# A change to a kernel

A Trainium2 kernel in raw Bass for eight cores. Each change is traced through the code before it is run; then its result is given, and at the end why.

## The inputs

From the reference program:

~~~python
kernel_name = 'mk_prb_d1_jaxref_1024_7e1069'
~~~

The reference program's inputs, by name, type and shape, before any split over the cores:

~~~text
L0_attn_x: float32 [32, 2048, 1024]
L0_attn_Wq: float32 [1024, 1024]
L0_attn_Wk: float32 [1024, 1024]
L0_attn_Wv: float32 [1024, 1024]
L0_attn_Wo: float32 [1024, 1024]
L0_attn_bo: float32 [1024]
L0_ffn_G1_R: float32 [1, 32, 4, 32]
L0_ffn_G2_R: float32 [4, 16, 1, 16]
L0_ffn_G1_I: float32 [1, 32, 4, 32]
L0_ffn_G2_I: float32 [4, 16, 1, 16]
L0_ffn_bias_real: float32 [512]
L0_ffn_bias_imag: float32 [512]
~~~

## The kernel

This version passes the check below. Parts that the changes do not touch are left out, as marked.

~~~python
import contextlib
import numpy as np
import ml_dtypes
import concourse.bass as bass
import concourse.mybir as mybir
from concourse.bass_utils import run_bass_kernel_spmd
F32 = mybir.dt.float32
BF16 = mybir.dt.bfloat16
AF = mybir.ActivationFunctionType
ALU = mybir.AluOpType
BF16NP = ml_dtypes.bfloat16
E = 1024
CH = 128
MC = 4
MAC = CH * MC
EPS = 1e-5
N_CORES = 8
NX = 4
NR = 3
FIRST_SLOT = -15
AHEAD = 8
def _consts():
    s = np.arange(128)[:, None]
    t = np.arange(128)[None, :]
    return {"c_const": np.concatenate([s <= t, s == t], axis=1).astype(BF16NP)}
def build(n_seq, L):
    nc = bass.Bass("TRN2", target_bir_lowering=False)
    CPS = L // CH
    NCH = n_seq * CPS
    NQ = 16 * (NCH // MC)
    x_d = nc.dram_tensor("x", [n_seq, L, E], F32, kind="ExternalInput").ap()
    y_d = nc.dram_tensor("y", [n_seq, L, E], F32, kind="ExternalOutput").ap()
    wk_d = nc.dram_tensor("wk", [8, 128, 8, 128], F32, kind="ExternalInput").ap()
    wq_d = nc.dram_tensor("wq", [8, 128, 8, 128], F32, kind="ExternalInput").ap()
    wv_d = nc.dram_tensor("wv", [2, 128, 8, 512], F32, kind="ExternalInput").ap()
    wo_d = nc.dram_tensor("wo", [2, 128, 8, 512], F32, kind="ExternalInput").ap()
    bo_d = nc.dram_tensor("bo", [E], F32, kind="ExternalInput").ap()
    bf_d = nc.dram_tensor("bf", [E], F32, kind="ExternalInput").ap()
    g1_d = nc.dram_tensor("g1", [128, 1024], F32, kind="ExternalInput").ap()
    g2_d = nc.dram_tensor("g2", [128, 128], F32, kind="ExternalInput").ap()
    const_d = nc.dram_tensor("c_const", [128, 256], BF16, kind="ExternalInput").ap()
    stack = contextlib.ExitStack()
    def sb(name, shape, dt):
        return stack.enter_context(nc.sbuf_tensor(name, shape, dt))
    def ps(name, shape, dt):
        return stack.enter_context(nc.psum_tensor(name, shape, dt))
    def sem(name):
        return stack.enter_context(nc.semaphore(name))
    with stack:
        wk = sb("wk_sb", [128, 8, 8, 128], BF16)
        wq = sb("wq_sb", [128, 8, 8, 128], BF16)
        wv = sb("wv_sb", [128, 2, 8, 512], BF16)
        wo = sb("wo_sb", [128, 2, 8, 512], BF16)
        mR = sb("mR", [128, 4, 512], BF16)
        mD = sb("mD", [128, 4, 512], BF16)
        mP = sb("mP", [128, 4, 512], BF16)
        xd = [sb(f"xd{i}", [128, 4, 128], BF16) for i in range(2)]
        xln = [sb(f"xln{i}", [128, E], F32) for i in range(NX)]
        res = [sb(f"res{i}", [128, E], F32) for i in range(NR)]
        bias = sb("bias", [128, E], F32)
        xn = [sb(f"xn{i}", [128, E], BF16) for i in range(2)]
        xfm = [sb(f"xfm{i}", [128, 8, MAC], BF16) for i in range(3)]
# ... lines 63 to 68 left out
        att = [sb(f"att{i}", [128, E], BF16) for i in range(2)]
# ... lines 70 to 81 left out
        G = [ps(f"G{i}", [128, 512], F32) for i in range(3)]
        K1 = ps("K1", [128, 512], F32)
        T = K1[:, :].bitcast(BF16)
        C = ps("C", [128, 1024], F32)
        S = ps("S", [128, 1024], F32)
        tabA = afm[:, :, :, :].rearrange("p q i t -> p (q i t)").bitcast(F32)
        tabB = xd[0][:, :, :].rearrange("p i t -> p (i t)").bitcast(F32)[:, 0:128]
        lent = xfm[2][:, :, :].rearrange("p i t -> p (i t)").bitcast(F32)
        prod, totR, totI, prod_v = lent[:, 0:512], lent[:, 512:1024], lent[:, 1024:1536], lent[:, 1536:2048]
        totI_v = [res[2][:, 0:512], res[2][:, 512:1024]]
        bf_tmp = res[1]
        l_const = sem("l_const")
        l_bias = sem("l_bias")
        l_tab = sem("l_tab")
        l_wk = [sem(f"l_wk{i}") for i in range(8)]
        l_wq = [sem(f"l_wq{i}") for i in range(4)]
        l_wv = [sem(f"l_wv{i}") for i in range(2)]
        l_wo = [sem(f"l_wo{i}") for i in range(2)]
        l_x = [sem(f"l_x{i}") for i in range(NX)]
# ... lines 101 to 105 left out
        p_xT, p_qk, p_v, p_sc = sem("p_xT"), sem("p_qk"), sem("p_v"), sem("p_sc")
        p_num, p_sd, p_out, p_k = sem("p_num"), sem("p_sd"), sem("p_out"), sem("p_k")
        d_set, d_bn, d_agg, d_nmr = sem("d_set"), sem("d_bn"), sem("d_agg"), sem("d_nmr")
        d_mat = sem("d_mat")
        d_min, d_phi, d_mask = sem("d_min"), sem("d_phi"), sem("d_mask")
        d_den, d_rec, d_att, d_k, d_fin = sem("d_den"), sem("d_rec"), sem("d_att"), sem("d_k"), sem("d_fin")
        a_ln, a_rstd, a_xn, a_exp = sem("a_ln"), sem("a_rstd"), sem("a_xn"), sem("a_exp")
        a_v, a_sh, a_warm, a_xfm = sem("a_v"), sem("a_sh"), sem("a_warm"), sem("a_xfm")
        g_bias, g_mul, g_sum, g_m, g_res = sem("g_bias"), sem("g_mul"), sem("g_sum"), sem("g_m"), sem("g_res")
        g_xd = sem("g_xd")
        slots = range(FIRST_SLOT, NCH + 1)
        def is_chunk(c):
            return 0 <= c < NCH
        def is_first(c):
            return c % CPS == 0
        def group0(s):
            return 4 * (s + 9) if s < -1 else 4 * (s + 5)
        def has_groups(s):
            return (-9 <= s < -1) or (s >= 3 and group0(s) < NQ)
        def last_bank(s):
            return G[0] if is_chunk(s - 1) else G[2]
        def stat_chunk(s):
            return s + 15 if s + 15 < AHEAD else s + 10 if s + 10 >= AHEAD else -1
        def norm_chunk(s):
            return s + 14 if s + 14 < AHEAD else s + 10 if s + 10 >= AHEAD else -1
        def heads66(t):
            return t[:, :].rearrange("p (h w) -> p h w", w=66)
        def sc_pos(h):
            return 8 * (h // 8) + 4 * (h % 2) + (h % 8) // 2
        def cols(c):
            return slice(CH * (c % MC), CH * (c % MC) + CH)
        def nth(c):
            return 16 * (c // 2 + 1)
        def nth_x(c):
            return nth(c - AHEAD)
        def rows(c):
            return c // CPS, slice((c % CPS) * CH, (c % CPS) * CH + CH)
        with nc.Block() as block:
            @block.gpsimd
            def _(gp):
                for i in range(2):
                    gp.dma_start(wk[:, i, :, :], wk_d[i]).then_inc(l_wk[i], 16)
                gp.wait_ge(l_tab, 2 * 16)
                for i in range(2, 8):
                    gp.dma_start(wk[:, i, :, :], wk_d[i]).then_inc(l_wk[i], 16)
                n_mul = n_sum = 0
                for p0 in range(4):
                    for i, total in enumerate((totR, totI) if p0 < 2 else (totR,)):
                        for c in range(4):
                            o = 512 * i + 128 * p0 + 32 * c
                            a = tabA[:, o:o + 32].rearrange("p (b o) -> p b o", o=1).broadcast_to((128, 32, 16))
                            o = 64 * i + 16 * c
                            b = tabB[:, o:o + 16].rearrange("p (o e) -> p o e", o=1).broadcast_to((128, 32, 16))
                            dst = total if c == 0 else prod
                            if n_sum > 0:
                                gp.wait_ge(g_sum, n_sum)
                            gp.tensor_tensor(dst.rearrange("p (b e) -> p b e", e=16), a, b, ALU.mult
                                             ).then_inc(g_mul, 1)
                            n_mul += 1
                            if c > 0:
                                gp.wait_ge(g_mul, n_mul)
                                gp.tensor_tensor(total, total, prod, ALU.add).then_inc(g_sum, 1)
                                n_sum += 1
                        if (p0, i) == (0, 0):
                            for q in range(4):
                                gp.dma_start(wq[:, 2 * q:2 * q + 2, :, :],
                                             wq_d[2 * q:2 * q + 2].rearrange("i p k f -> p i k f")).then_inc(l_wq[q], 16)
                        if (p0, i) == (0, 1):
                            for h in range(2):
                                gp.dma_start(wv[:, h, :, :], wv_d[h]).then_inc(l_wv[h], 16)
                        if (p0, i) == (1, 0):
                            for h in range(2):
                                gp.dma_start(wo[:, h, :, :], wo_d[h]).then_inc(l_wo[h], 16)
                    gp.wait_ge(g_sum, n_sum)
                    if p0 >= 2:
                        gp.wait_ge(d_mat, 7 * (p0 - 1))
                    im = totI if p0 < 2 else totI_v[p0 - 2]
                    gp.tensor_copy(mR[:, p0, :], totR).then_inc(g_m, 1)
                    gp.tensor_tensor(mD[:, p0, :], totR, im, ALU.subtract).then_inc(g_m, 1)
                    gp.tensor_tensor(mP[:, p0, :], totR, im, ALU.add).then_inc(g_m, 1)
                    gp.wait_ge(g_m, 3 * p0 + 3)
                    if p0 == 2:
                        gp.wait_ge(l_bias, 32)
                        gp.tensor_tensor(bias[:, :], bias[:, :], bf_tmp[:, :], ALU.add).then_inc(g_bias, 1)
                gp.wait_ge(g_bias, 1)
                for b in range(NCH):
                    if b < AHEAD:
                        gp.wait_ge(a_xfm, b + 1)
                    else:
                        gp.wait_ge(l_xT[b % 2], nth_x(b))
                    if b >= 2:
                        gp.wait_ge(p_k, b - 1)
                    f = xfm[(b // MC) % 3]
                    gp.tensor_tensor(xd[b % 2][:, :, :], f[:, 0:4, cols(b)], f[:, 4:8, cols(b)], ALU.subtract
                                     ).then_inc(g_xd, 1)
                    gp.wait_ge(l_r[b % NR], 16 * (b // NR + 1))
                    gp.tensor_tensor(res[b % NR][:, :], res[b % NR][:, :], bias[:, :], ALU.add).then_inc(g_res, 1)
            @block.sync
            def _(sp):
                def load_x(k):
                    q, r = rows(k)
                    sp.dma_start(xln[k % NX][:, :], x_d[q, r, :]).then_inc(l_x[k % NX], 16)
                def load_res(b):
                    q, r = rows(b)
                    sp.dma_start(res[b % NR][:, :], x_d[q, r, :]).then_inc(l_r[b % NR], 16)
                sp.dma_start(const[:, :], const_d).then_inc(l_const, 16)
                load_x(0)
                sp.dma_start(tabA, g1_d).then_inc(l_tab, 16)
                sp.dma_start(tabB, g2_d).then_inc(l_tab, 16)
                for k in range(1, NX):
                    load_x(k)
                for s in range(FIRST_SLOT, NCH + 2):
                    b = s - 1
                    if is_chunk(b):
                        sp.wait_ge(d_att, 2 * b + 2)
                        if b == 0:
                            sp.wait_ge(g_m, 12)
                        if b >= 2:
                            sp.wait_ge(p_out, 2 * (b - 2) + 2)
                        sp.dma_start_transpose(afm[:, b % 2, :, :], att[b % 2][:, :]).then_inc(l_aT[b % 2], 16)
                    c = s + 1
                    if is_chunk(c):
                        if c % MC == 0:
                            sp.wait_ge(d_phi, 16 * (c // MC) + 8)
                        if c >= 2:
                            sp.wait_ge(p_sd, c - 1)
                        sp.dma_start_transpose(pk[c % 2][:, :].rearrange("p (i f) -> p i f", f=128),
                                               phk[(c // MC) % 2][:, c % MC, :, :]).then_inc(l_kT[c % 2], 16)
                    k = s + 13
                    if 0 <= k < AHEAD:
                        sp.wait_ge(a_xn, k + 1)
                        load_x(k + NX)
                    k = s + 9
                    if k >= AHEAD and is_chunk(k):
                        sp.wait_ge(a_xn, k + 1)
                        if k == AHEAD:
                            sp.wait_ge(g_m, 12)
                        if k >= 12:
                            sp.wait_ge(p_out, 2 * (k - 12) + 2)
                            sp.wait_ge(g_xd, k - 11)
                        sp.dma_start_transpose(xfm[(k // MC) % 3][:, :, cols(k)], xn[k % 2][:, :]
                                               ).then_inc(l_xT[k % 2], 16)
                        if is_chunk(k + NX):
                            load_x(k + NX)
                    if s == -5:
                        sp.dma_start(bias[:, :], bo_d.rearrange("(o k) -> o k", o=1).broadcast_to((128, E))
                                     ).then_inc(l_bias, 16)
                        sp.dma_start(bf_tmp[:, :], bf_d.rearrange("(o k) -> o k", o=1).broadcast_to((128, E))
                                     ).then_inc(l_bias, 16)
                    if is_chunk(s - 2):
                        q, r = rows(s - 2)
                        sp.wait_ge(d_fin, 2 * (s - 2) + 2)
                        sp.dma_start(y_d[q, r, :], res[(s - 2) % NR][:, :]).then_inc(l_st[(s - 2) % NR], 16)
                    b = s
                    if is_chunk(b):
# ... lines 261 to 267 left out
                for i in range(NR):
                    sp.wait_ge(l_st[i], 16 * len(range(i, NCH, NR)))
            @block.tensor
            def _(pe):
                def project(n, bank):
                    m, g = n // 16, n % 16
                    w = (wk, wq)[g // 8]
                    i = g % 8
                    if g == 0 and m < 2:
                        pe.wait_ge(a_xfm, 4 * m + 4)
                    elif g == 0:
                        pe.wait_ge(l_xT[0], nth_x(4 * m + 2))
                        pe.wait_ge(l_xT[1], nth_x(4 * m + 3))
                    if m == 0:
                        if g < 8:
                            pe.wait_ge(l_wk[i], 16)
                        else:
                            pe.wait_ge(l_wq[i // 2], 16)
                    for kc in range(8):
                        mm = pe.matmul(bank[:, :], w[:, i, kc, :], xfm[m % 3][:, kc, :],
                                       start=(kc == 0), stop=(kc == 7))
                    mm.then_inc(p_qk, 1)
                def values(c, h, bank):
                    if c == 0:
                        pe.wait_ge(l_wv[h], 16)
                    for kc in range(8):
                        mm = pe.matmul(bank[:, :], xfm[(c // MC) % 3][:, kc, cols(c)], wv[:, h, kc, :],
                                       start=(kc == 0), stop=(kc == 7))
                    mm.then_inc(p_v, 1)
                def outputs(b, h, bank):
                    if b == 0:
                        pe.wait_ge(g_m, 12)
                        pe.wait_ge(l_wo[h], 16)
                    f, m = xfm[(b // MC) % 3], (mD, mP)[h]
                    for kc in range(4):
                        pe.matmul(bank[:, :], f[:, (4, 0)[h] + kc, cols(b)], m[:, kc, :], start=(kc == 0), stop=False)
                    if h == 0:
                        pe.wait_ge(l_aT[b % 2], nth(b))
                    for ic in range(8):
                        mm = pe.matmul(bank[:, :], afm[:, b % 2, ic, :], wo[:, h, ic, :], start=False, stop=(ic == 7))
                    mm.then_inc(p_out, 1)
                def shared_product(b):
                    pe.wait_ge(g_xd, b + 1)
                    if b == 0:
                        pe.wait_ge(g_m, 12)
                        pe.wait_ge(a_xfm, AHEAD)
                    else:
                        pe.wait_ge(d_k, 2 * (b - 1) + 2)
                    for kc in range(4):
                        mm = pe.matmul(K1[:, :], xd[b % 2][:, kc, :], mR[:, kc, :], start=(kc == 0), stop=(kc == 3))
                    mm.then_inc(p_k, 1)
                def scores(c, h):
                    a = (c // MC) % 2
                    for j in range(4):
                        for odd in (0, 1):
                            hd = 8 * h + 2 * j + odd
                            lo = 64 * odd
                            mm = pe.matmul(C[:, 512 * odd + 128 * j:512 * odd + 128 * j + 128],
                                           phk[a][lo:lo + 64, c % MC, hd // 2, :],
                                           phq[a][lo:lo + 64, hd // 2, cols(c)], start=True, stop=True)
                    mm.then_inc(p_sc, 1)
# ... lines 329 to 353 left out
                def transposes(k):
                    pe.wait_ge(a_xn, k + 1)
                    if k == 0:
                        pe.wait_ge(l_const, 16)
                    else:
                        pe.wait_ge(a_xfm, k)
                    for i in range(8):
                        t = pe.transpose(T[:, 128 * i:128 * i + 128], xn[k % 2][:, 128 * i:128 * i + 128], ident)
                    t.then_inc(p_xT, 1)
                for s in slots:
                    n = group0(s)
                    new, now, old = s + 1, s, s - 1
                    if has_groups(s):
                        if s == 3:
                            pe.wait_ge(a_v, 2 * (new - 1) + 2)
                        elif s > 3:
                            pe.wait_ge(d_phi, n)
                        elif n >= 4:
                            pe.wait_ge(d_phi, n - 3)
                        project(n, G[0])
                    if is_chunk(new):
# ... lines 375 to 383 left out
                        elif new >= 1:
                            pe.wait_ge(a_v, 2 * (new - 1) + 1)
                        else:
                            pe.wait_ge(d_phi, 4 * AHEAD - 1)
                        values(new, 0, G[1])
                    if has_groups(s):
                        if old >= 1:
                            pe.wait_ge(d_fin, 2 * (old - 1) + 1)
                        elif n >= 4:
                            pe.wait_ge(d_phi, n)
                        project(n + 1, G[2])
                    if is_chunk(new):
                        pe.wait_ge(d_mask, 2 * new + 1)
                        scores(new, 1)
                    if is_chunk(now):
                        pe.wait_ge(l_kT[now % 2], nth(now))
                        pe.wait_ge(a_v, 2 * now + 2)
                        if now > 0:
                            pe.wait_ge(a_sh, 2 * now)
                        state(now)
                    if is_chunk(new):
                        if has_groups(s):
                            pe.wait_ge(d_phi, n + 1)
                        elif new >= 1:
                            pe.wait_ge(a_v, 2 * (new - 1) + 2)
                        else:
                            pe.wait_ge(d_phi, 4 * AHEAD - 3)
                        values(new, 1, G[0])
                    if has_groups(s):
# ... lines 413 to 431 left out
                    if is_chunk(old):
                        if has_groups(s):
                            pe.wait_ge(d_phi, n + 2)
                        elif old >= 1:
                            pe.wait_ge(d_fin, 2 * (old - 1) + 1)
                        else:
                            pe.wait_ge(d_phi, 4 * AHEAD)
                        outputs(old, 0, G[2])
                    if has_groups(s):
                        if not is_chunk(old):
                            pe.wait_ge(d_phi, n + 2)
                        elif is_chunk(new):
                            pe.wait_ge(a_v, 2 * new + 2)
                        project(n + 3, last_bank(s))
                    if is_chunk(now):
                        pe.wait_ge(d_att, 2 * now + 1)
                        numerators(now, 1)
                    if is_chunk(old):
                        if has_groups(s):
                            pe.wait_ge(d_phi, n + 3)
                        elif is_chunk(new):
                            pe.wait_ge(a_v, 2 * new + 1)
                        elif old >= 1:
                            pe.wait_ge(d_fin, 2 * (old - 1) + 2)
                        outputs(old, 1, G[1])
                    if 0 <= s + 14 < AHEAD:
                        transposes(s + 14)
            @block.vector
            def _(dv):
                def stats(k):
                    if k >= 2:
                        dv.wait_ge(a_xn, k - 1)
                        dv.wait_ge(d_agg, k - 1)
                    dv.wait_ge(l_x[k % NX], 16 * (k // NX + 1))
                    x, t = xln[k % NX], st6[k % 2]
                    dv.bn_stats(t[:, 0:6], x[:, 0:512]).then_inc(d_bn, 1)
                    dv.bn_stats(t[:, 6:12], x[:, 512:1024]).then_inc(d_bn, 1)
                    dv.bn_aggr(mv[k % 2][:, 0:2], t[:, :])._wait_ge(d_bn, 2 * k + 2).then_inc(d_agg, 1)
                def mean_by_std(k):
                    i = k % 2
                    dv.scalar_tensor_tensor(nmr[i][:, 0:1], mv[i][:, 0:1], -1.0, rstd[i][:, 0:1],
                                            ALU.mult, ALU.mult)._wait_ge(a_rstd, k + 1).then_inc(d_nmr, 1)
                def phi(n, bank):
                    m, g = n // 16, n % 16
                    if g < 8:
                        dst = phk[m % 2][:, :, g, :]
                    else:
                        dst = phq[m % 2][:, g - 8, :].rearrange("p (j t) -> p j t", t=CH)
                    if m >= 2 and g == 0:
                        dv.wait_ge(p_sc, 8 * (m - 1))
                        dv.wait_ge(l_kT[0], nth(4 * (m - 1) - 2))
                        dv.wait_ge(l_kT[1], nth(4 * (m - 1) - 1))
                    if m >= 2 and g == 8:
                        dv.wait_ge(p_num, 8 * (m - 1))
                    e = esc[n % 4]
                    dv.tensor_scalar(e[:, :], e[:, :], 1.0, None, ALU.min)._wait_ge(a_exp, n + 1).then_inc(d_min, 1)
                    dv.scalar_tensor_tensor(dst, bank[:, :].rearrange("p (j t) -> p j t", t=CH), 0.0,
                                            e[:, :].rearrange("p (j t) -> p j t", t=CH), ALU.max, ALU.add
                                            )._wait_ge(d_min, n + 1).then_inc(d_phi, 1)
                def masked(c, h):
                    if c == 0 and h == 0:
                        dv.wait_ge(l_const, 16)
                    if c >= 2:
                        dv.wait_ge(p_num, 2 * (c - 2) + h + 1)
                    dv.tensor_tensor(
                        sc[c % 2][:, 1024 * h:1024 * h + 1024].rearrange("p (j t) -> p j t", t=128),
                        C[:, :].rearrange("p (j t) -> p j t", t=128),
                        mask.rearrange("p (o t) -> p o t", o=1).broadcast_to((128, 8, 128)),
                        ALU.mult)._wait_ge(p_sc, 2 * c + h + 1).then_inc(d_mask, 1)
                def quotient(c, h):
                    i = 2 * c + h
                    view = C[:, :].rearrange("p (k w) -> p k w", k=2)[:, :, 0:264].rearrange("p k (j w) -> p k j w", w=66)
                    if c >= 2 and h == 0:
                        dv.wait_ge(l_aT[c % 2], nth(c - 2))
                    if i > 0:
                        dv.wait_ge(d_att, i)
                    dv.tensor_scalar(den[:, :].rearrange("p (k j) -> p k j", k=2), view[:, :, :, 64],
                                     EPS, None, ALU.add)._wait_ge(p_num, i + 1).then_inc(d_den, 1)
                    dv.reciprocal(rec[:, :], den[:, :])._wait_ge(d_den, i + 1).then_inc(d_rec, 1)
                    dv.tensor_tensor(
                        att[c % 2][:, 512 * h:512 * h + 512].rearrange("p (k j w) -> p k j w", k=2, w=64),
                        view[:, :, :, 0:64],
                        rec[:, :].rearrange("p (k j o) -> p k j o", k=2, o=1).broadcast_to((128, 2, 4, 64)),
                        ALU.mult)._wait_ge(d_rec, i + 1).then_inc(d_att, 1)
                def finish(b, h, bank):
                    r = res[b % NR][:, 512 * h:512 * h + 512]
                    dv.wait_ge(d_k, 2 * b + h + 1)
                    dv.tensor_tensor(r, bank[:, :], r, ALU.add)._wait_ge(p_out, 2 * b + h + 1).then_inc(d_fin, 1)
                def finish_shared(b, h):
                    r = res[b % NR][:, 512 * h:512 * h + 512]
                    if h == 0:
                        dv.wait_ge(g_res, b + 1)
                    dv.tensor_tensor(r, r, K1[:, :], (ALU.add, ALU.subtract)[h])._wait_ge(p_k, b + 1).then_inc(d_k, 1)
                def matrix_step(j):
                    p0, i = 2 + j // 7, j % 7
                    total = totI_v[p0 - 2]
                    if j == 0:
                        dv.wait_ge(l_tab, 2 * 16)
                    else:
                        dv.wait_ge(d_mat, j)
                    if i == 0 or i % 2 == 1:
                        c = (i + 1) // 2
                        o = 512 + 128 * p0 + 32 * c
                        a = tabA[:, o:o + 32].rearrange("p (b o) -> p b o", o=1).broadcast_to((128, 32, 16))
                        o = 64 + 16 * c
                        b = tabB[:, o:o + 16].rearrange("p (o e) -> p o e", o=1).broadcast_to((128, 32, 16))
                        dst = total if c == 0 else prod_v
                        dv.tensor_tensor(dst.rearrange("p (b e) -> p b e", e=16), a, b, ALU.mult).then_inc(d_mat, 1)
                    else:
                        dv.tensor_tensor(total, total, prod_v, ALU.add).then_inc(d_mat, 1)
# ... lines 542 to 547 left out
                for s in slots:
                    n = group0(s)
                    new, now, old = s + 1, s, s - 1
                    if has_groups(s):
                        phi(n, G[0])
                    if is_chunk(new):
                        masked(new, 0)
                    if has_groups(s):
                        phi(n + 1, G[2])
                    if is_chunk(new):
                        masked(new, 1)
                    if is_chunk(stat_chunk(s)):
                        stats(stat_chunk(s))
                    if -9 <= s < -2:
                        matrix_step(2 * (s + 9))
                    if has_groups(s):
                        phi(n + 2, G[1])
                    if is_chunk(now):
                        quotient(now, 0)
                    if is_chunk(norm_chunk(s)):
                        mean_by_std(norm_chunk(s))
                    if -9 <= s < -2:
                        matrix_step(2 * (s + 9) + 1)
                    if is_chunk(old):
                        finish_shared(old, 0)
                        finish_shared(old, 1)
# ... lines 574 to 577 left out
                        quotient(now, 1)
                    if is_chunk(old):
                        finish(old, 1, G[1])
            @block.scalar
            def _(ac):
                def exps(n, bank):
                    if n >= 4:
                        ac.wait_ge(d_phi, n - 3)
                    ac.activation(esc[n % 4][:, :], bank[:, :], AF.Exp)._wait_ge(p_qk, n + 1).then_inc(a_exp, 1)
                def values_out(c, h, bank):
                    if c >= 2 and h == 0:
                        ac.wait_ge(p_num, 2 * (c - 2) + 2)
                        ac.wait_ge(p_sd, c - 1)
                    ac.copy(heads66(vt[c % 2])[:, 8 * h:8 * h + 8, 0:64],
                            bank[:, :].rearrange("p (h w) -> p h w", w=64)
                            )._wait_ge(p_v, 2 * c + h + 1).then_inc(a_v, 1)
                def shadow(c):
                    if c >= 1:
                        ac.wait_ge(p_num, 2 * (c - 1) + 2)
                    ac.wait_ge(p_sd, c + 1)
                    for odd in (0, 1):
                        lo = 64 * odd
                        dst = heads66(sbf[c % 2])[lo:lo + 64, odd::2, 0:65].rearrange("p (k q) w -> p k q w", k=2)
                        src = S[lo:lo + 64, :].rearrange("p (k w) -> p k w", k=2)[:, :, 0:260]
                        ac.copy(dst, src.rearrange("p k (q w) -> p k q w", w=65)).then_inc(a_sh, 1)
                def inv_std(k):
                    i = k % 2
                    if k >= 2:
                        ac.wait_ge(a_xn, k - 1)
                    ac.activation(lnv[i][:, :], mv[i][:, 1:2], AF.Ln, bias=epsc[:, 0:1], scale=1.0
                                  )._wait_ge(d_agg, k + 1).then_inc(a_ln, 1)
                    ac.activation(rstd[i][:, :], lnv[i][:, :], AF.Exp, bias=0.0, scale=-0.5
                                  )._wait_ge(a_ln, k + 1).then_inc(a_rstd, 1)
                def normalize(k):
                    i = k % 2
                    if k >= AHEAD + 2:
                        ac.wait_ge(l_xT[i], nth_x(k - 2))
                    elif k >= 2:
                        ac.wait_ge(p_xT, k - 1)
                    ac.activation(xn[i][:, :], xln[k % NX][:, :], AF.Identity, bias=nmr[i][:, 0:1],
                                  scale=rstd[i][:, 0:1])._wait_ge(d_nmr, k + 1).then_inc(a_xn, 1)
                def feature_major(k):
                    ac.copy(xfm[(k // MC) % 3][:, :, cols(k)], T.rearrange("p (i t) -> p i t", t=128)
                            )._wait_ge(p_xT, k + 1).then_inc(a_xfm, 1)
                ac.wait_ge(d_set, 7)
                ac.activation(lnv[1][:, :], epsc[:, :], AF.Ln).then_inc(a_warm, 1)
                ac.wait_ge(a_warm, 1)
                for s in slots:
                    n = group0(s)
                    new, now = s + 1, s
                    if has_groups(s):
                        exps(n, G[0])
                    if is_chunk(new):
                        values_out(new, 0, G[1])
# ... lines 632 to 634 left out
                        values_out(new, 1, G[0])
                    if has_groups(s):
                        exps(n + 2, G[1])
                    if is_chunk(stat_chunk(s)):
                        inv_std(stat_chunk(s))
                    if 0 <= s + 13 < AHEAD:
                        feature_major(s + 13)
                    if is_chunk(now):
                        shadow(now)
                    if is_chunk(norm_chunk(s)):
                        normalize(norm_chunk(s))
                    if has_groups(s):
                        exps(n + 3, last_bank(s))
    return nc
def kernel(**inputs):
    def arr(k):
        return np.asarray(inputs[k])
# ... lines 652 to 664 left out
    shared["g2"] = np.tile(np.concatenate(g2, axis=1), (8, 1))
    in_maps = []
    for core in range(N_CORES):
# ... lines 668 to 670 left out
    res = run_bass_kernel_spmd(nc, in_maps, core_ids=list(range(N_CORES)))
    out = np.concatenate([np.asarray(r["y"]) for r in res.results], axis=0)
    return out.astype(np.float32, copy=False)
~~~

## The check

Each version is built for the chip and then run in the instruction-level simulator with its race detector on. The run must end, and the outputs must be finite and agree with the reference within bounds. A version can fail by a data race, a semaphore race, a deadlock, NaN or inf, wrong values, a read of memory that it has not written, or a refusal by the build. The simulator fills memory that was never written with NaN and refuses most reads of bytes that still belong to an earlier tile.

## Change 1, to the kernel above

~~~diff
--- before.py
+++ after.py
@@ -17,7 +17,7 @@
 N_CORES = 8
 NX = 4
 NR = 3
-FIRST_SLOT = -15
+FIRST_SLOT = -13
 AHEAD = 8
 def _consts():
     s = np.arange(128)[:, None]
@@ -84,11 +84,13 @@
         T = K1[:, :].bitcast(BF16)
         C = ps("C", [128, 1024], F32)
         S = ps("S", [128, 1024], F32)
+        S0 = S[:, 0:512]
         tabA = afm[:, :, :, :].rearrange("p q i t -> p (q i t)").bitcast(F32)
         tabB = xd[0][:, :, :].rearrange("p i t -> p (i t)").bitcast(F32)[:, 0:128]
         lent = xfm[2][:, :, :].rearrange("p i t -> p (i t)").bitcast(F32)
         prod, totR, totI, prod_v = lent[:, 0:512], lent[:, 512:1024], lent[:, 1024:1536], lent[:, 1536:2048]
-        totI_v = [res[2][:, 0:512], res[2][:, 512:1024]]
+        real = [totR, totR, totI, att[0][:, :].bitcast(F32)]
+        imag = [totI, att[1][:, :].bitcast(F32), res[2][:, 0:512], res[2][:, 512:1024]]
         bf_tmp = res[1]
         l_const = sem("l_const")
         l_bias = sem("l_bias")
@@ -107,10 +109,10 @@
         p_num, p_sd, p_out, p_k = sem("p_num"), sem("p_sd"), sem("p_out"), sem("p_k")
         d_set, d_bn, d_agg, d_nmr = sem("d_set"), sem("d_bn"), sem("d_agg"), sem("d_nmr")
         d_mat = sem("d_mat")
-        d_min, d_phi, d_mask = sem("d_min"), sem("d_phi"), sem("d_mask")
+        d_min, d_phi, d_mask, d_xfm = sem("d_min"), sem("d_phi"), sem("d_mask"), sem("d_xfm")
         d_den, d_rec, d_att, d_k, d_fin = sem("d_den"), sem("d_rec"), sem("d_att"), sem("d_k"), sem("d_fin")
         a_ln, a_rstd, a_xn, a_exp = sem("a_ln"), sem("a_rstd"), sem("a_xn"), sem("a_exp")
-        a_v, a_sh, a_warm, a_xfm = sem("a_v"), sem("a_sh"), sem("a_warm"), sem("a_xfm")
+        a_v, a_sh, a_warm, a_relu = sem("a_v"), sem("a_sh"), sem("a_warm"), sem("a_relu")
         g_bias, g_mul, g_sum, g_m, g_res = sem("g_bias"), sem("g_mul"), sem("g_sum"), sem("g_m"), sem("g_res")
         g_xd = sem("g_xd")
         slots = range(FIRST_SLOT, NCH + 1)
@@ -123,11 +125,11 @@
         def has_groups(s):
             return (-9 <= s < -1) or (s >= 3 and group0(s) < NQ)
         def last_bank(s):
-            return G[0] if is_chunk(s - 1) else G[2]
-        def stat_chunk(s):
-            return s + 15 if s + 15 < AHEAD else s + 10 if s + 10 >= AHEAD else -1
-        def norm_chunk(s):
-            return s + 14 if s + 14 < AHEAD else s + 10 if s + 10 >= AHEAD else -1
+            return G[0] if is_chunk(s - 1) else S0
+        def first_chunk(s):
+            return s + 13 if s + 13 < AHEAD else -1
+        def late_chunk(s):
+            return s + 10 if s + 10 >= AHEAD else -1
         def heads66(t):
             return t[:, :].rearrange("p (h w) -> p h w", w=66)
         def sc_pos(h):
@@ -143,54 +145,50 @@
         with nc.Block() as block:
             @block.gpsimd
             def _(gp):
-                for i in range(2):
+                gp.wait_ge(l_x[3], 16)
+                for i in range(8):
                     gp.dma_start(wk[:, i, :, :], wk_d[i]).then_inc(l_wk[i], 16)
+                for q in range(4):
+                    gp.dma_start(wq[:, 2 * q:2 * q + 2, :, :],
+                                 wq_d[2 * q:2 * q + 2].rearrange("i p k f -> p i k f")).then_inc(l_wq[q], 16)
                 gp.wait_ge(l_tab, 2 * 16)
-                for i in range(2, 8):
-                    gp.dma_start(wk[:, i, :, :], wk_d[i]).then_inc(l_wk[i], 16)
-                n_mul = n_sum = 0
-                for p0 in range(4):
-                    for i, total in enumerate((totR, totI) if p0 < 2 else (totR,)):
-                        for c in range(4):
-                            o = 512 * i + 128 * p0 + 32 * c
-                            a = tabA[:, o:o + 32].rearrange("p (b o) -> p b o", o=1).broadcast_to((128, 32, 16))
-                            o = 64 * i + 16 * c
-                            b = tabB[:, o:o + 16].rearrange("p (o e) -> p o e", o=1).broadcast_to((128, 32, 16))
-                            dst = total if c == 0 else prod
-                            if n_sum > 0:
-                                gp.wait_ge(g_sum, n_sum)
-                            gp.tensor_tensor(dst.rearrange("p (b e) -> p b e", e=16), a, b, ALU.mult
-                                             ).then_inc(g_mul, 1)
-                            n_mul += 1
-                            if c > 0:
-                                gp.wait_ge(g_mul, n_mul)
-                                gp.tensor_tensor(total, total, prod, ALU.add).then_inc(g_sum, 1)
-                                n_sum += 1
-                        if (p0, i) == (0, 0):
-                            for q in range(4):
-                                gp.dma_start(wq[:, 2 * q:2 * q + 2, :, :],
-                                             wq_d[2 * q:2 * q + 2].rearrange("i p k f -> p i k f")).then_inc(l_wq[q], 16)
-                        if (p0, i) == (0, 1):
-                            for h in range(2):
-                                gp.dma_start(wv[:, h, :, :], wv_d[h]).then_inc(l_wv[h], 16)
-                        if (p0, i) == (1, 0):
-                            for h in range(2):
-                                gp.dma_start(wo[:, h, :, :], wo_d[h]).then_inc(l_wo[h], 16)
+                n_mul = n_sum = n_m = 0
+                blocks = [(0, 0), (0, 1), (1, 0), (2, 0), (3, 0)]
+                for p0, i in blocks:
+                    total = (real, imag)[i][p0]
+                    for c in range(4):
+                        o = 512 * i + 128 * p0 + 32 * c
+                        a = tabA[:, o:o + 32].rearrange("p (b o) -> p b o", o=1).broadcast_to((128, 32, 16))
+                        o = 64 * i + 16 * c
+                        b = tabB[:, o:o + 16].rearrange("p (o e) -> p o e", o=1).broadcast_to((128, 32, 16))
+                        dst = total if c == 0 else prod
+                        if n_sum > 0:
+                            gp.wait_ge(g_sum, n_sum)
+                        gp.tensor_tensor(dst.rearrange("p (b e) -> p b e", e=16), a, b, ALU.mult
+                                         ).then_inc(g_mul, 1)
+                        n_mul += 1
+                        if c > 0:
+                            gp.wait_ge(g_mul, n_mul)
+                            gp.tensor_tensor(total, total, prod, ALU.add).then_inc(g_sum, 1)
+                            n_sum += 1
+                    if (p0, i) == (0, 1):
+                        for h in range(2):
+                            gp.dma_start(wv[:, h, :, :], wv_d[h]).then_inc(l_wv[h], 16)
+                    if (p0, i) == (1, 0):
+                        for h in range(2):
+                            gp.dma_start(wo[:, h, :, :], wo_d[h]).then_inc(l_wo[h], 16)
                     gp.wait_ge(g_sum, n_sum)
-                    if p0 >= 2:
-                        gp.wait_ge(d_mat, 7 * (p0 - 1))
-                    im = totI if p0 < 2 else totI_v[p0 - 2]
-                    gp.tensor_copy(mR[:, p0, :], totR).then_inc(g_m, 1)
-                    gp.tensor_tensor(mD[:, p0, :], totR, im, ALU.subtract).then_inc(g_m, 1)
-                    gp.tensor_tensor(mP[:, p0, :], totR, im, ALU.add).then_inc(g_m, 1)
-                    gp.wait_ge(g_m, 3 * p0 + 3)
-                    if p0 == 2:
-                        gp.wait_ge(l_bias, 32)
-                        gp.tensor_tensor(bias[:, :], bias[:, :], bf_tmp[:, :], ALU.add).then_inc(g_bias, 1)
-                gp.wait_ge(g_bias, 1)
+                    for q in [0] if (p0, i) == (0, 1) else [1, 2, 3] if p0 == 3 else []:
+                        if q > 0:
+                            gp.wait_ge(d_mat, 7 * q)
+                        gp.tensor_copy(mR[:, q, :], real[q]).then_inc(g_m, 1)
+                        gp.tensor_tensor(mD[:, q, :], real[q], imag[q], ALU.subtract).then_inc(g_m, 1)
+                        gp.tensor_tensor(mP[:, q, :], real[q], imag[q], ALU.add).then_inc(g_m, 1)
+                        n_m += 3
+                        gp.wait_ge(g_m, n_m)
                 for b in range(NCH):
                     if b < AHEAD:
-                        gp.wait_ge(a_xfm, b + 1)
+                        gp.wait_ge(d_xfm, b + 1)
                     else:
                         gp.wait_ge(l_xT[b % 2], nth_x(b))
                     if b >= 2:
@@ -198,6 +196,10 @@
                     f = xfm[(b // MC) % 3]
                     gp.tensor_tensor(xd[b % 2][:, :, :], f[:, 0:4, cols(b)], f[:, 4:8, cols(b)], ALU.subtract
                                      ).then_inc(g_xd, 1)
+                    if b == 0:
+                        gp.wait_ge(l_bias, 32)
+                        gp.tensor_tensor(bias[:, :], bias[:, :], bf_tmp[:, :], ALU.add).then_inc(g_bias, 1)
+                        gp.wait_ge(g_bias, 1)
                     gp.wait_ge(l_r[b % NR], 16 * (b // NR + 1))
                     gp.tensor_tensor(res[b % NR][:, :], res[b % NR][:, :], bias[:, :], ALU.add).then_inc(g_res, 1)
             @block.sync
@@ -208,12 +210,12 @@
                 def load_res(b):
                     q, r = rows(b)
                     sp.dma_start(res[b % NR][:, :], x_d[q, r, :]).then_inc(l_r[b % NR], 16)
+                load_x(0)
                 sp.dma_start(const[:, :], const_d).then_inc(l_const, 16)
-                load_x(0)
+                for k in range(1, NX):
+                    load_x(k)
                 sp.dma_start(tabA, g1_d).then_inc(l_tab, 16)
                 sp.dma_start(tabB, g2_d).then_inc(l_tab, 16)
-                for k in range(1, NX):
-                    load_x(k)
                 for s in range(FIRST_SLOT, NCH + 2):
                     b = s - 1
                     if is_chunk(b):
@@ -231,9 +233,11 @@
                             sp.wait_ge(p_sd, c - 1)
                         sp.dma_start_transpose(pk[c % 2][:, :].rearrange("p (i f) -> p i f", f=128),
                                                phk[(c // MC) % 2][:, c % MC, :, :]).then_inc(l_kT[c % 2], 16)
-                    k = s + 13
+                    k = s + 13 if s < -9 else s + 9
                     if 0 <= k < AHEAD:
                         sp.wait_ge(a_xn, k + 1)
+                        if k >= NX:
+                            sp.wait_ge(d_phi, 4 * k)
                         load_x(k + NX)
                     k = s + 9
                     if k >= AHEAD and is_chunk(k):
@@ -247,7 +251,7 @@
                                                ).then_inc(l_xT[k % 2], 16)
                         if is_chunk(k + NX):
                             load_x(k + NX)
-                    if s == -5:
+                    if s == -2:
                         sp.dma_start(bias[:, :], bo_d.rearrange("(o k) -> o k", o=1).broadcast_to((128, E))
                                      ).then_inc(l_bias, 16)
                         sp.dma_start(bf_tmp[:, :], bf_d.rearrange("(o k) -> o k", o=1).broadcast_to((128, E))
@@ -274,7 +278,7 @@
                     w = (wk, wq)[g // 8]
                     i = g % 8
                     if g == 0 and m < 2:
-                        pe.wait_ge(a_xfm, 4 * m + 4)
+                        pe.wait_ge(d_xfm, 4 * m + 4)
                     elif g == 0:
                         pe.wait_ge(l_xT[0], nth_x(4 * m + 2))
                         pe.wait_ge(l_xT[1], nth_x(4 * m + 3))
@@ -310,7 +314,7 @@
                     pe.wait_ge(g_xd, b + 1)
                     if b == 0:
                         pe.wait_ge(g_m, 12)
-                        pe.wait_ge(a_xfm, AHEAD)
+                        pe.wait_ge(d_xfm, AHEAD)
                     else:
                         pe.wait_ge(d_k, 2 * (b - 1) + 2)
                     for kc in range(4):
@@ -356,13 +360,15 @@
                     if k == 0:
                         pe.wait_ge(l_const, 16)
                     else:
-                        pe.wait_ge(a_xfm, k)
+                        pe.wait_ge(d_xfm, k)
                     for i in range(8):
                         t = pe.transpose(T[:, 128 * i:128 * i + 128], xn[k % 2][:, 128 * i:128 * i + 128], ident)
                     t.then_inc(p_xT, 1)
                 for s in slots:
                     n = group0(s)
                     new, now, old = s + 1, s, s - 1
+                    if 0 <= first_chunk(s) < 4:
+                        transposes(first_chunk(s))
                     if has_groups(s):
                         if s == 3:
                             pe.wait_ge(a_v, 2 * (new - 1) + 2)
@@ -390,8 +396,10 @@
                         if old >= 1:
                             pe.wait_ge(d_fin, 2 * (old - 1) + 1)
                         elif n >= 4:
-                            pe.wait_ge(d_phi, n)
+                            pe.wait_ge(d_phi, n - 2)
                         project(n + 1, G[2])
+                    if first_chunk(s) >= 4:
+                        transposes(first_chunk(s))
                     if is_chunk(new):
                         pe.wait_ge(d_mask, 2 * new + 1)
                         scores(new, 1)
@@ -400,6 +408,8 @@
                         pe.wait_ge(a_v, 2 * now + 2)
                         if now > 0:
                             pe.wait_ge(a_sh, 2 * now)
+                        else:
+                            pe.wait_ge(d_phi, 4 * AHEAD)
                         state(now)
                     if is_chunk(new):
                         if has_groups(s):
@@ -439,7 +449,8 @@
                         outputs(old, 0, G[2])
                     if has_groups(s):
                         if not is_chunk(old):
-                            pe.wait_ge(d_phi, n + 2)
+                            if n >= 4:
+                                pe.wait_ge(d_phi, n)
                         elif is_chunk(new):
                             pe.wait_ge(a_v, 2 * new + 2)
                         project(n + 3, last_bank(s))
@@ -454,8 +465,6 @@
                         elif old >= 1:
                             pe.wait_ge(d_fin, 2 * (old - 1) + 2)
                         outputs(old, 1, G[1])
-                    if 0 <= s + 14 < AHEAD:
-                        transposes(s + 14)
             @block.vector
             def _(dv):
                 def stats(k):
@@ -484,10 +493,16 @@
                     if m >= 2 and g == 8:
                         dv.wait_ge(p_num, 8 * (m - 1))
                     e = esc[n % 4]
-                    dv.tensor_scalar(e[:, :], e[:, :], 1.0, None, ALU.min)._wait_ge(a_exp, n + 1).then_inc(d_min, 1)
-                    dv.scalar_tensor_tensor(dst, bank[:, :].rearrange("p (j t) -> p j t", t=CH), 0.0,
-                                            e[:, :].rearrange("p (j t) -> p j t", t=CH), ALU.max, ALU.add
-                                            )._wait_ge(d_min, n + 1).then_inc(d_phi, 1)
+                    if m < 2:
+                        dv.scalar_tensor_tensor(dst, bank[:, :].rearrange("p (j t) -> p j t", t=CH), 1.0,
+                                                e[:, :].rearrange("p (j t) -> p j t", t=CH), ALU.add, ALU.min
+                                                )._wait_ge(a_relu, n + 1).then_inc(d_phi, 1)
+                    else:
+                        dv.tensor_scalar(e[:, :], e[:, :], 1.0, None, ALU.min
+                                         )._wait_ge(a_exp, n + 1).then_inc(d_min, 1)
+                        dv.scalar_tensor_tensor(dst, bank[:, :].rearrange("p (j t) -> p j t", t=CH), 0.0,
+                                                e[:, :].rearrange("p (j t) -> p j t", t=CH), ALU.max, ALU.add
+                                                )._wait_ge(d_min, n + 1 - 4 * AHEAD).then_inc(d_phi, 1)
                 def masked(c, h):
                     if c == 0 and h == 0:
                         dv.wait_ge(l_const, 16)
@@ -503,7 +518,9 @@
                     view = C[:, :].rearrange("p (k w) -> p k w", k=2)[:, :, 0:264].rearrange("p k (j w) -> p k j w", w=66)
                     if c >= 2 and h == 0:
                         dv.wait_ge(l_aT[c % 2], nth(c - 2))
-                    if i > 0:
+                    if i == 0:
+                        dv.wait_ge(g_m, 12)
+                    else:
                         dv.wait_ge(d_att, i)
                     dv.tensor_scalar(den[:, :].rearrange("p (k j) -> p k j", k=2), view[:, :, :, 64],
                                      EPS, None, ALU.add)._wait_ge(p_num, i + 1).then_inc(d_den, 1)
@@ -522,9 +539,12 @@
                     if h == 0:
                         dv.wait_ge(g_res, b + 1)
                     dv.tensor_tensor(r, r, K1[:, :], (ALU.add, ALU.subtract)[h])._wait_ge(p_k, b + 1).then_inc(d_k, 1)
+                def feature_major(k):
+                    dv.tensor_copy(xfm[(k // MC) % 3][:, :, cols(k)], T.rearrange("p (i t) -> p i t", t=128)
+                                   )._wait_ge(p_xT, k + 1).then_inc(d_xfm, 1)
                 def matrix_step(j):
-                    p0, i = 2 + j // 7, j % 7
-                    total = totI_v[p0 - 2]
+                    p0, i = 1 + j // 7, j % 7
+                    total = imag[p0]
                     if j == 0:
                         dv.wait_ge(l_tab, 2 * 16)
                     else:
@@ -548,6 +568,13 @@
                 for s in slots:
                     n = group0(s)
                     new, now, old = s + 1, s, s - 1
+                    k = first_chunk(s)
+                    if 0 <= k <= 4:
+                        stats(k)
+                    if 0 <= k:
+                        mean_by_std(k)
+                    if 1 <= k <= 4:
+                        feature_major(k - 1)
                     if has_groups(s):
                         phi(n, G[0])
                     if is_chunk(new):
@@ -556,18 +583,26 @@
                         phi(n + 1, G[2])
                     if is_chunk(new):
                         masked(new, 1)
-                    if is_chunk(stat_chunk(s)):
-                        stats(stat_chunk(s))
-                    if -9 <= s < -2:
-                        matrix_step(2 * (s + 9))
+                    if is_chunk(late_chunk(s)):
+                        stats(late_chunk(s))
+                    if 4 <= k:
+                        feature_major(k)
+                    if -9 <= s < -5:
+                        matrix_step(s + 9)
+                    if -5 <= s < -1:
+                        matrix_step(4 * (s + 6))
+                        matrix_step(4 * (s + 6) + 1)
                     if has_groups(s):
                         phi(n + 2, G[1])
                     if is_chunk(now):
                         quotient(now, 0)
-                    if is_chunk(norm_chunk(s)):
-                        mean_by_std(norm_chunk(s))
-                    if -9 <= s < -2:
-                        matrix_step(2 * (s + 9) + 1)
+                    if is_chunk(late_chunk(s)):
+                        mean_by_std(late_chunk(s))
+                    if -5 <= s < -1:
+                        matrix_step(4 * (s + 6) + 2)
+                        matrix_step(4 * (s + 6) + 3)
+                    if s == -2:
+                        matrix_step(20)
                     if is_chunk(old):
                         finish_shared(old, 0)
                         finish_shared(old, 1)
@@ -578,12 +613,16 @@
                         quotient(now, 1)
                     if is_chunk(old):
                         finish(old, 1, G[1])
+                    if 4 <= k < AHEAD - 1:
+                        stats(k + 1)
             @block.scalar
             def _(ac):
                 def exps(n, bank):
                     if n >= 4:
                         ac.wait_ge(d_phi, n - 3)
                     ac.activation(esc[n % 4][:, :], bank[:, :], AF.Exp)._wait_ge(p_qk, n + 1).then_inc(a_exp, 1)
+                    if n < 4 * AHEAD:
+                        ac.activation(bank[:, :], bank[:, :], AF.Relu)._wait_ge(a_exp, n + 1).then_inc(a_relu, 1)
                 def values_out(c, h, bank):
                     if c >= 2 and h == 0:
                         ac.wait_ge(p_num, 2 * (c - 2) + 2)
@@ -616,15 +655,15 @@
                         ac.wait_ge(p_xT, k - 1)
                     ac.activation(xn[i][:, :], xln[k % NX][:, :], AF.Identity, bias=nmr[i][:, 0:1],
                                   scale=rstd[i][:, 0:1])._wait_ge(d_nmr, k + 1).then_inc(a_xn, 1)
-                def feature_major(k):
-                    ac.copy(xfm[(k // MC) % 3][:, :, cols(k)], T.rearrange("p (i t) -> p i t", t=128)
-                            )._wait_ge(p_xT, k + 1).then_inc(a_xfm, 1)
                 ac.wait_ge(d_set, 7)
                 ac.activation(lnv[1][:, :], epsc[:, :], AF.Ln).then_inc(a_warm, 1)
                 ac.wait_ge(a_warm, 1)
                 for s in slots:
                     n = group0(s)
                     new, now = s + 1, s
+                    if first_chunk(s) >= 0:
+                        inv_std(first_chunk(s))
+                        normalize(first_chunk(s))
                     if has_groups(s):
                         exps(n, G[0])
                     if is_chunk(new):
@@ -635,14 +674,12 @@
                         values_out(new, 1, G[0])
                     if has_groups(s):
                         exps(n + 2, G[1])
-                    if is_chunk(stat_chunk(s)):
-                        inv_std(stat_chunk(s))
-                    if 0 <= s + 13 < AHEAD:
-                        feature_major(s + 13)
+                    if is_chunk(late_chunk(s)):
+                        inv_std(late_chunk(s))
                     if is_chunk(now):
                         shadow(now)
-                    if is_chunk(norm_chunk(s)):
-                        normalize(norm_chunk(s))
+                    if is_chunk(late_chunk(s)):
+                        normalize(late_chunk(s))
                     if has_groups(s):
                         exps(n + 3, last_bank(s))
     return nc
~~~

### Trace

1. Hunks in order.
   - `FIRST_SLOT` becomes -13.
   - `S0 = S[:, 0:512]` is added. `real`/`imag` lend `att[0]`, `att[1]` and `res[2]`.
   - `a_xfm` gives way to `d_xfm`; `a_relu` is new.
   - `last_bank` uses `S0`. `first_chunk`/`late_chunk` replace the stat/norm helpers.
   - gpsimd: DMA order, matrix blocks, bias add after `xd` of chunk 0.
   - sync: x loads come first, `k = s + 13 if s < -9 else s + 9` feeds `load_x(k + NX)`, bias load at s == -2.
   - tensor: transposes move; waits for G[2] and `last_bank` change.
   - vector: `phi` has two forms, `feature_major` arrives, 21 matrix steps.
   - scalar: a Relu in place on the bank; `feature_major` leaves.

2. Slots. `first_chunk` gives k = 0 at s = -13, 4 at -9 and 7 at -6. Vector runs `stats(0..4)` at the slot heads and `stats(5..7)` at the ends of s = -9, -8, -7. `feature_major(0..3)` come at s = -12..-9 and 4..7 at s = -9..-6, so each runs once. Group 0 needs `d_xfm` 4, and `feature_major(3)` precedes `phi(0)` on vector. Group 16 at s = -5 needs 8, given at s = -6. No cycle appears here.

3. T shares K1. `transposes(k)` waits `d_xfm` >= k, so the previous copy out is complete. `xn[k % 2]` is rewritten after `p_xT` >= k - 1. Both reuses are closed by those lines.

4. Do the new exps/phi counts agree? For n < 32, `exps` does Exp (waits `p_qk`), then Relu on the same bank waiting `a_exp` n + 1, incrementing `a_relu`. `phi` waits `a_relu` n + 1 and computes min(relu + 1, exp), which equals the old max(x, 0) + min(exp, 1). ScalarE may write fp32 PSUM (the Trainium skill, PSUM page). For n = 32, `d_min` is incremented for the first time and the wait is n + 1 - 32 = 1. The counts agree.

5. Banks. G[2] now holds only group n + 1 before chunk work: `project(n + 1, G[2])` waits `d_phi` n - 2, meaning group n - 3 is done, the last user. S0 holds n + 3: the wait `d_phi` n covers group n - 1. The first `state(0)` waits `d_phi` 32 before writing S. These are consistent. The body of `state` is left out.

6. Matrix lending. Steps 0..3 run at s = -9..-6, 4..7 at -5, 8..11 at -4, 12..15 at -3, 16..19 and 20 at -2: 21 in all, each once. GpSimd waits `d_mat` 7*q for q = 1, 2, 3. `totI` is rewritten as `real[2]` only after `gp.wait_ge(g_m, n_m)` for q = 0. `att` is first written by `quotient(0, 0)`, which now waits `g_m` 12. The `xfm[2]` scratch is first overwritten by the k = 8 transpose, which also waits `g_m` 12. `bf_tmp` is `res[1]`, loaded at s = -2; `load_res` calls are in left-out lines, so nothing is claimed on them.

7. Which loads does sync issue? Question: does the new expression name each k once?
   - s = -13..-10: s < -9, so k = 0..3, giving `load_x(4..7)`.
   - s = -9: the test is false, so k = s + 9 = 0. The guard `0 <= k < AHEAD` holds, `sp.wait_ge(a_xn, 1)` is already met, `k >= NX` is false, and `load_x(4)` is issued again.
   - s = -8, -7, -6: k = 1, 2, 3, giving `load_x(5)`, `load_x(6)`, `load_x(7)` again.
   - s = -5..-2: k = 4..7, with `d_phi` 16..28, giving `load_x(8..11)`.
   The old text ran `k = s + 13` over 0..7 and issued 4..11 once each.

8. Is the second `load_x(4)` ordered with anything? Between `load_x(7)` at s = -10 and it, sync meets no other wait: the chunk branches at s = -9 are false, the later `k >= AHEAD` test is false, and `s == -2` is false. The strongest thing sync has observed is `a_xn` >= 4.
   - Against the first `load_x(4)`: both write `xln[0]`. Sync never waits on `l_x[0]`. Chunk 3's normalization proves nothing of chunk 4's load. The Trainium skill's DMA page says two DMAs on one queue are not ordered, only the completion semaphore orders them. Write against write stays open.
   - Against readers: `stats(4)` waits `l_x[0]` >= 32 and reads `xln[0]`; `normalize(4)` increments `a_xn` to 5. The second write waits only for `a_xn` 4, so it can land during either read.
   The repeats for 5, 6 and 7 stand the same way, on `xln[1..3]`, since their waits are `a_xn` 2, 3 and 4, long met.

9. Could equal bytes excuse it? Both transfers bring the same rows, so values for chunks 4..7 would match. The accesses nonetheless remain unordered, and the check runs a race detector.

10. The semaphore side: `l_x[0]` gets 16 from chunk 0, then 16 and 16 from the twin loads, then 16 from chunk 8. `stats(4)` waits 32, which mixed increments of the twins can meet. `stats(8)` waits 16 * (8 // 4 + 1) = 48, which the twin alone reaches, so it need not wait for `load_x(8)`, and chunk 8 may be read too early. That is a semaphore fault as well, and a possible wrong value later.

11. Remaining places. In the gpsimd loop `bias` is added after `l_bias` 32 and followed by `g_bias` 1 before `res` uses it. The old `g_bias` wait is therefore preserved. Nothing else found.

12. Weighing. The duplicate loads are issued on every schedule, and the second DMA into `xln[0]` has no ordering with the first one's write or with `stats(4)`. A DMA writes its data before its completion increment, so the memory conflict is met ahead of the semaphore one, which stays the nearest alternative. Wrong values for chunk 8 would come later. The forecast is a failure by a data race on the `xln` buffers.

Verdict before the run: it fails with a data race (chance of passing: 4 in 100).

### Result

The version failed with a data race.

~~~text
RaceCondition: Single-core race (core 0)
WRITE(xln0) without proper synchronization with prior op READ(xln0) which is DVE instruction #27, but this WRITE is only synchronized with DVE instructions through #25. The current op is SDMA packets on HWDGE queue of SP (qSPDynamicHW) engines 0,1,2,3,4,5,6,7,8,9,10,11,12,13,14,15 (#11 on engine 0).
Prior Instruction I-11258 : DVE BNStats out=[dt.float32@st6_0_set:[[12, 128], [1, 6]]] in=[dt.float32@xln0_set:[[1024, 128], [1, 512]]]  update:S[d_bn]++1
Current Instruction I-495 :  SP DMACopy out=[dt.float32@xln0_set:[[1024, 128], [1, 1024]]] in=[dt.float32@x_set+524288:[[1024, 128], [1, 1024]]] queue=qSPDynamicHW mode=Copy oob_is_err=True cce_op=AluOpType.bypass single_packet=False ant_dge_precooked=True  update:S[l_x0]+=16
~~~

## Trying a fix

Steps 7 and 8 found this fault. The SP write to `xln0` at x offset 524288, row 512, is the repeated `load_x(4)` at s = -9. DVE #27 is the first `bn_stats` of `stats(4)`; `a_xn` 4 covers DVE only through #25, likely `mean_by_std(3)`.

~~~diff
--- before.py
+++ after.py
@@ -234,5 +234,5 @@
                         sp.dma_start_transpose(pk[c % 2][:, :].rearrange("p (i f) -> p i f", f=128),
                                                phk[(c // MC) % 2][:, c % MC, :, :]).then_inc(l_kT[c % 2], 16)
-                    k = s + 13 if s < -9 else s + 9
+                    k = s + 13 if s < -9 else s + 9 if s >= -5 else -1
                     if 0 <= k < AHEAD:
                         sp.wait_ge(a_xn, k + 1)
~~~

Sync now issues `load_x(4..7)` at s = -13..-10, nothing at s = -9..-6, and `load_x(8..11)` at s = -5..-2. Each buffer is rewritten only after its own `a_xn`, and every `l_x` count is again 16 per chunk. Chunk 8 is loaded before `stats(8)` at s = -2, so no wait loses its source. The remaining risk is a second fault around `S0` in `state`, or around `res[1]` in the left-out loads; it seems small. Chance of passing: 86 in 100.

The patched version passed the check.

The pass confirms that removing the second pass over k = 0..3 is enough for the simulator's check; the patched version was not run on a chip. The patch cures the fault: it removes the repeated loads, adds no wait and keeps the later loads at s = -5..-2. Restricting the guard under the index to `s < -9 or k >= NX` would do the same. Matching #25 to `mean_by_std(3)` needs no left-out line: with waits not counted, the printed vector code puts `feature_major(2)` (#26) directly before the first `bn_stats` of `stats(4)` (#27), and `mean_by_std(3)` (#25) before that.

## Why change 1 failed

A write into a buffer must be ordered after the earlier reads of it. The message applies that rule, and a wait whose count covers only work before those reads supplies no such order. Before the change `k = s + 13` took each value once, so each load into an `xln` buffer followed the `a_xn` count of the chunk it replaced and preceded every read of its own chunk.

On a chip the twin copies carry equal rows, but the extra 16 on `l_x[0]` would let `stats(8)` pass its wait of 48 without chunk 8's load, so stale rows could be normalized (not run).

The trace in hindsight. The forecast was right. Steps 7 and 8 decided it: the recounted index and the missing order between the repeated load and `stats(4)` both hold. Step 10's sums also hold: 16 + 16 + 16 = 48 before chunk 8's load.

Step 12 ranked the memory conflict ahead of the semaphore one, and the message agrees; the semaphore fault was never reported. The patched version has neither, since each load is issued once.

Steps 5 and 6 rested partly on left-out lines (`state`, the `load_res` calls), as said there; the pass settles those doubts for the simulator only.

To carry over. When a loop index that issues DMAs becomes a piecewise function of the slot, list the index for every slot across the seam: a repeated value reloads a buffer whose waits are already met and shifts the semaphore counts of later loads.
